# A change to a kernel

A Trainium2 kernel in Tile for eight cores. Each change is traced through the code before it is run; then its result is given, and at the end why.

## The inputs

From the reference program:

~~~python
kernel_name = 'mk_xattn_ffn_d1_seqx_r4_1e1269'
~~~

The reference program's inputs, by name, type and shape, before any split over the cores:

~~~text
x: bfloat16 [4, 512, 512]
ctx_512: bfloat16 [4, 512, 128]
L0_xattn_W0: bfloat16 [8, 128, 64]
L0_xattn_a_self0: bfloat16 [8, 64]
L0_xattn_a_neigh0: bfloat16 [8, 64]
L0_xattn_b0: bfloat16 [8, 64]
L0_xattn_W1: bfloat16 [8, 512, 64]
L0_xattn_a_self1: bfloat16 [8, 64]
L0_xattn_a_neigh1: bfloat16 [8, 64]
L0_xattn_b1: bfloat16 [8, 64]
L0_ffn_gate_up_proj: bfloat16 [4, 512, 1024]
L0_ffn_down_proj: bfloat16 [4, 512, 512]
~~~

## The kernel

This version passes the check below.

~~~python
from concourse import bass, mybir
from concourse.libnrt import (
    TRN2_NUM_CORES_PER_NODE,
    PhysicalAddress,
    get_dma_mask_from_physical,
    logical_to_physical_core_id,
)
from concourse.masks import make_identity
BF = mybir.dt.bfloat16
F32 = mybir.dt.float32
ALU = mybir.AluOpType
ACTF = mybir.ActivationFunctionType
ENG = mybir.EngineType
H = 8
O = 64
MASKV = -10000000000.0
def input_shard_spec():
    pair = ("core_a", "core_b")
    return {"x": (pair, "hbm", None), "ctx_512": (pair, None, None)}
def _route(arm, dst_rank):
    logical = arm.logical
    target = logical - logical % 8 + dst_rank
    phys = logical_to_physical_core_id(target, arm.node_id_4, trn_type="TRN2")
    mask = get_dma_mask_from_physical(arm.pa.phys, phys)
    return PhysicalAddress.from_phys(phys), mask
def kernel(tc, ins, outs):
    nc = tc.nc
    PE, ACT, DVE, POOL, SP = nc.tensor, nc.scalar, nc.vector, nc.gpsimd, nc.sync
    ins = {k: v[tuple(slice(None) for _ in v.shape)] for k, v in ins.items()}
    x, ctx, out = ins["x"], ins["ctx_512"], outs[0]
    out = out[tuple(slice(None) for _ in out.shape)]
    with (
        tc.sbuf_pool(name="const", bufs=1) as cp,
        tc.sbuf_pool(name="work", bufs=2) as wp,
        tc.psum_pool(name="big", bufs=4) as pb,
        tc.psum_pool(name="tp", bufs=2) as pt,
        tc.psum_pool(name="acc", bufs=2) as pa,
    ):
        hT = cp.tile([128, 2, 4, 128], BF, name="hT")
        hTm = cp.tile([128, 2, 4, 128], BF, name="hTm")
        pieces = [(0, 0, slice(0, 512)), (0, 1, slice(0, 512)), (1, 0, slice(0, 512))]
        pieces += [(1, 1, slice(256 * k, 256 * k + 256)) for k in range(2)]
        gath = [
            cp.tile([128, 8, c.stop - c.start], BF, name="gath%d" % k)
            for k, (_, _, c) in enumerate(pieces)
        ]
        with tc.collective(
            replica_groups=[list(range(8))], shared_outs=[hTm[:]] + [g[:] for g in gath], sems=8
        ) as cc, tc.manual_schedule(
            engines={ENG.PE, ENG.Activation, ENG.DVE, ENG.Pool}
        ):
            ident = cp.tile([128, 128], BF, name="ident")
            make_identity(nc, ident[:])
            a_nat = [cp.tile([16, 2, O], BF, name="a_nat%d" % l) for l in range(2)]
            def load_a(l, eng):
                for k, nm in enumerate(("a_self", "a_neigh")):
                    eng.dma_start(a_nat[l][8 * k : 8 * k + 8, 0, :], ins["L0_xattn_%s%d" % (nm, l)])
            load_a(0, ACT)
            W0 = cp.tile([128, H, O], BF, name="W0")
            ACT.dma_start(W0[:], ins["L0_xattn_W0"].rearrange("h f o -> f h o"))
            hf = SP.snap(SP.partition_id() % 2)
            own, oth = hf * 256, 256 - hf * 256
            ctx_sb = cp.tile([128, 4, 128], BF, name="ctx_sb")
            for k, off in ((0, own), (1, oth)):
                SP.dma_start(
                    ctx_sb[64 * k : 64 * k + 64, :, :],
                    ctx[0, bass.ds(off, 256), :].rearrange("(g q) f -> g q f", q=4),
                )
            xm = cp.tile([128, 2, 2, 256], BF, name="xm")
            x_nat = cp.tile([128, 2, 512], BF, name="x_nat")
            xv = x[0].rearrange("(g b e) c -> e g b c", b=2, e=2)
            for k, off in ((0, own), (1, oth)):
                SP.dma_start(xm[:, :, k, :], xv[:, :, :, bass.ds(off, 256)])
            warm = cp.tile([128, 1], F32, name="warm")
            ACT.activation(warm[:], nc.const_aps.tensor(0.0, [128, 1], F32), ACTF.Exp)
            brow = cp.tile([128, 2, 512], BF, name="brow")
            DVE.memset(brow[:], 0.0)
            for l in range(2):
                SP.dma_start(
                    brow[0:1, l, :], ins["L0_xattn_b%d" % l].rearrange("h o -> (h o)").unsqueeze(0)
                )
            W1 = cp.tile([128, 4, H, O], BF, name="W1")
            for kc in range(4):
                SP.dma_start(
                    W1[:, kc],
                    ins["L0_xattn_W1"][:, 128 * kc : 128 * kc + 128, :].rearrange("h f o -> f h o"),
                )
            for e2 in range(2):
                SP.dma_start(x_nat[64 * e2 : 64 * e2 + 64, :, :], xv[e2])
            Wgu = cp.tile([128, 4, 4, 1024], BF, name="Wgu")
            Wd = cp.tile([128, 4, 4, 512], BF, name="Wd")
            for e in range(4):
                SP.dma_start(
                    Wgu[:, e], ins["L0_ffn_gate_up_proj"][e].rearrange("(k p) d -> p k d", p=128)
                )
                SP.dma_start(
                    Wd[:, e], ins["L0_ffn_down_proj"][e].rearrange("(k p) d -> p k d", p=128)
                )
            wa0 = cp.tile([128, 128], BF, name="wa0")
            POOL.memset(wa0[:], 0.0)
            pm = cp.tile([128, 4], F32, name="pm")
            POOL.memset(pm[:], 0.0)
            for lo, c, val in ((32, 0, 0.2), (0, 1, 1.0), (0, 2, 0.2), (32, 3, 1.0)):
                POOL.memset(pm[lo : lo + 8, c : c + 1], val)
            amask = cp.tile([128, 4, 2, 8], BF, name="amask")
            POOL.memset(amask[:], 0.0)
            for h2 in range(2):
                for c in range(4):
                    POOL.memset(amask[64 * h2 : 64 * h2 + 64, c, :, 2 * c + h2], 1.0)
            mhalf = cp.tile([128, 2], F32, name="mhalf")
            POOL.memset(mhalf[:], -0.5)
            feat = [cp.tile([128, 4, H, O + 1], BF, name="feat%d" % l) for l in range(2)]
            POOL.memset(feat[0][:, :, :, O : O + 1], 1.0)
            load_a(1, POOL)
            wa1 = cp.tile([128, 4, 128], BF, name="wa1")
            POOL.memset(wa1[:], 0.0)
            POOL.memset(feat[1][:, :, :, O : O + 1], 1.0)
            dmask = cp.tile([128, 8], BF, name="dmask")
            DVE.tensor_tensor(dmask[:], ident[:, 0:8], ident[:, 32:40], op=ALU.add)
            first = ident[:, 0:1].to_broadcast([128, 128])
            def wt(W):
                WT_ps = pt.tile([128, 4, 128], BF, name="WT_ps", tag="tp")
                for c in range(4):
                    PE.transpose(
                        WT_ps[:, c, :], W[:, 2 * c : 2 * c + 2, :].rearrange("p h o -> p (h o)"), ident[:]
                    )
                return WT_ps
            def wt_out(WT_ps, evac):
                WT = wp.tile([128, 4, 128], BF, name="WT")
                evac(WT[:], WT_ps[:])
                return WT
            def times_a(WT, l):
                wa_ps = pa.tile([128, 16], F32, name="wa_ps", tag="acc")
                for c in range(4):
                    PE.matmul(wa_ps[:], WT[:, c, :], A[l][:, c, :], start=c == 0, stop=c == 3)
                return wa_ps
            def wa_out(wa_ps, wa):
                DVE.tensor_copy(
                    wa[:, 0:64].rearrange("p (s k) -> p s k", s=2)[:, :, 0:8],
                    wa_ps[:].rearrange("p (s k) -> p s k", s=2),
                )
            def rstd_of(mv, name):
                rstd = cp.tile([128, 1], F32, name=name + "_rstd")
                ve = cp.tile([128, 1], F32, name=name + "_ve")
                DVE.tensor_scalar(ve[:], mv[:, 1:2], 1e-5, None, op0=ALU.add)
                POOL.tensor_tensor(rstd[:], ve[:], mhalf[:, 0:1], op=ALU.pow)
                return rstd
            M = cp.tile([128, 2, 512], F32, name="M")
            mst = {}
            def mask_part(b, k):
                if b not in mst:
                    mst[b] = wp.tile([128, 2, 6], F32, name="ln1_st")
                DVE.bn_stats(mst[b][:, k, :], xm[:, b, k, :])
            def mask_coef(b, between=lambda: None):
                mv = wp.tile([128, 2], F32, name="ln1_mv")
                nmean = wp.tile([128, 1], F32, name="nmean")
                ve = wp.tile([128, 1], F32, name="ln1_ve")
                ma = cp.tile([128, 1], F32, name="ma%d" % b)
                mb = cp.tile([128, 1], F32, name="mb%d" % b)
                DVE.bn_aggr(mv[:], mst[b][:].rearrange("p a s -> p (a s)"))
                between()
                DVE.tensor_scalar(ve[:], mv[:, 1:2], 1e-5, 1.0 / (MASKV * MASKV), op0=ALU.add, op1=ALU.mult)
                POOL.tensor_tensor(ma[:], ve[:], mhalf[:, 0:1], op=ALU.pow)
                DVE.tensor_scalar(nmean[:], mv[:, 0:1], -1.0, None, op0=ALU.mult)
                return nmean, ma, mb
            def mask(b, coef, engs):
                nmean, ma, mb = coef
                DVE.tensor_scalar(mb[:], ma[:], nmean[:], MASKV, op0=ALU.mult, op1=ALU.add)
                for eng, k, g0, g1 in engs:
                    eng.tensor_scalar(
                        M[:, b, 256 * k : 256 * k + 256].rearrange("p (q g) -> p g q", q=4)[:, g0:g1],
                        xm[:, b, k, :].rearrange("p (g q) -> p g q", q=4)[:, g0:g1],
                        ma[:], mb[:], op0=ALU.mult, op1=ALU.add,
                    )
            def project(l, pieces, pool=pt, tag="tp"):
                f_ps = pool.tile([128, 512], F32, name="f_ps", tag=tag)
                for k, (wgt, mv) in enumerate(pieces):
                    PE.matmul(f_ps[:], wgt, mv, start=k == 0, stop=False)
                PE.matmul(f_ps[:], first, brow[:, l, :], start=False, stop=True)
                return f_ps
            def project_out(l, jc, f_ps, evac=ACT.copy):
                evac(feat[l][:, jc, :, 0:O], f_ps[:].rearrange("p (h o) -> p h o", h=H))
            rhs = [cp.tile([128, 512], BF, name="rhs%d" % l) for l in range(2)]
            lhs = [cp.tile([128, 2, H, 128], BF, name="lhs%d" % l) for l in range(2)]
            sb = [cp.tile([128, 2, 128], BF, name="sb%d" % l) for l in range(2)]
            def make_rhs(l, c0, r_ps, eng=DVE):
                n = r_ps.shape[-1]
                dst = rhs[l][:, c0 : c0 + n]
                if eng is ACT:
                    ACT.activation(dst, r_ps, ACTF.Identity, bias=pm[:, 1:2], scale=pm[:, 0:1])
                else:
                    DVE.tensor_scalar(dst, r_ps, pm[:, 0:1], pm[:, 1:2], op0=ALU.mult, op1=ALU.add)
            def make_sb(l, b, r_ps, eng=DVE):
                if eng is ACT:
                    ACT.activation(
                        sb[l][:, b, :], r_ps, ACTF.Identity, bias=pm[:, 3:4], scale=pm[:, 2:3]
                    )
                else:
                    DVE.tensor_scalar(
                        sb[l][:, b, :], r_ps, pm[:, 2:3], pm[:, 3:4], op0=ALU.mult, op1=ALU.add
                    )
            def make_lhs(l, b, h0, h1, eng):
                eng.tensor_tensor(
                    lhs[l][:, b, h0:h1, :],
                    sb[l][:, b, :].unsqueeze(1).to_broadcast([128, h1 - h0, 128]),
                    dmask[:, h0:h1].unsqueeze(2).to_broadcast([128, h1 - h0, 128]),
                    op=ALU.mult,
                )
            class Attention:
                def __init__(self, l, pre, out):
                    self.l, self.pre, self.out = l, pre, out
                    self.zt, self.Rt, self.pt_, self.ot = {}, {}, {}, {}
                    self.pTs, self.pTp, self.vx = {}, {}, {}
                def z(self, i, k):
                    b, hp = divmod(i, 4)
                    z_ps = self.zt[i, k] = pb.tile([128, 512], F32, name="z_ps", tag="big")
                    PE.matmul(
                        z_ps[:], lhs[self.l][:, b, 2 * hp + k, :], rhs[self.l][:], start=True, stop=True
                    )
                def relu(self, i, k):
                    R = self.Rt[i, k] = wp.tile([128, 512], BF, name="R", bufs=4)
                    ACT.activation(R[:], self.zt[i, k][:], ACTF.Relu, scale=4.0)
                def add(self, i, k):
                    PE.matmul(
                        self.zt[i, k][:], ident[:], self.Rt[i, k][:],
                        start=False, stop=True, skip_group_check=True,
                    )
                def soft(self, i, k):
                    ne = wp.tile([128, 512], F32, name="ne", bufs=4)
                    nm = wp.tile([128, 1], F32, name="nm", bufs=6)
                    DVE.tensor_tensor_reduce(
                        ne[:], self.zt[i, k][:], M[:, i // 4, :], scale=-1.0, scalar=3.0e38,
                        op0=ALU.add, op1=ALU.min, accum_out=nm[:],
                    )
                    p = self.pt_[i, k] = wp.tile([128, 512], BF, name="p", bufs=4)
                    ACT.activation(p[:], ne[:], ACTF.Exp, bias=nm[:], scale=-1.0)
                def trans(self, i, k):
                    if k == 0:
                        self.pTp[i] = pt.tile([128, 2, 4, 128], BF, name="pT_ps", tag="tp")
                        self.pTs[i] = wp.tile([128, 2, 4, 128], BF, name="pT", bufs=2)
                    for jc in range(4):
                        PE.transpose(
                            self.pTp[i][:, k, jc, :], self.pt_[i, k][:, 128 * jc : 128 * jc + 128], ident[:]
                        )
                def evac(self, i, ks=slice(0, 2)):
                    DVE.tensor_copy(self.pTs[i][:, ks], self.pTp[i][:, ks])
                def mul(self, i, k):
                    if k == 0 and (i >= 6 or i % 2 == 0):
                        o_ps = pa.tile([128, 4, O + 1], F32, name="o_ps", tag="acc")
                        self.ot[i] = o_ps[:, 0:2]
                        if i < 6:
                            self.ot[i, "pair"] = o_ps
                            self.ot[i + 1] = o_ps[:, 2:4]
                    pT = self.pTs[i, k] if i == 7 else self.pTs[i][:, k]
                    for jc in range(4):
                        PE.matmul(
                            self.ot[i][:, k, :], pT[:, jc, :],
                            feat[self.l][:, jc, 2 * (i % 4) + k, :], start=jc == 0, stop=jc == 3,
                        )
                def norm(self, i, n, between=lambda: None):
                    o = self.ot[i, "pair"] if n == 2 else self.ot[i]
                    rinv = wp.tile([128, 4], F32, name="rinv", bufs=4)[:, 0 : 2 * n]
                    v = wp.tile([128, 4, O], F32, name="v", bufs=4)[:, 0 : 2 * n]
                    ex = wp.tile([128, 4, O], F32, name="ex", bufs=4)[:, 0 : 2 * n]
                    DVE.reciprocal(rinv, o[:, :, O])
                    between()
                    DVE.tensor_tensor(
                        v, o[:, :, 0:O], rinv.unsqueeze(2).to_broadcast([128, 2 * n, O]), op=ALU.mult
                    )
                    self.vx[i] = [v, ex]
                    if i < 4:
                        self.side(i, n)
                def side(self, i, n):
                    self.vx[i].append(self.pre(i // 4, slice(2 * (i % 4), 2 * (i % 4) + 2 * n), self.vx[i][0]))
                def expo(self, i):
                    ACT.activation(self.vx[i][1], self.vx[i][0], ACTF.Exp)
                def elu(self, i, n):
                    v, ex, t = self.vx[i]
                    self.out(i // 4, slice(2 * (i % 4), 2 * (i % 4) + 2 * n), t, ex)
                def start(self, fill):
                    for k in range(2):
                        self.z(0, k)
                        self.relu(0, k)
                    for k in range(2):
                        self.z(1, k)
                    for k in range(2):
                        self.add(0, k)
                    fill()
                def step(self, i, fill=lambda where: None):
                    self.relu(i + 1, 0)
                    self.soft(i, 0)
                    if i >= 4 and i % 2 == 0:
                        self.expo(i - 4)
                    fill("a")
                    self.relu(i + 1, 1)
                    self.soft(i, 1)
                    if i >= 1:
                        self.trans(i - 1, 1)
                    if i >= 2:
                        self.mul(i - 2, 0)
                        self.mul(i - 2, 1)
                    self.add(i + 1, 0)
                    if i + 2 < 8:
                        self.z(i + 2, 0)
                    if i >= 1:
                        self.evac(i - 1)
                    if i >= 3 and i % 2 == 1:
                        self.norm(i - 3, 2)
                    if i >= 4 and i % 2 == 0:
                        self.elu(i - 4, 2)
                    fill("m")
                    self.trans(i, 0)
                    if i + 2 < 8:
                        self.z(i + 2, 1)
                    self.add(i + 1, 1)
                    fill("c")
                def last(self, fill):
                    self.soft(7, 0)
                    fill("a")
                    self.soft(7, 1)
                    self.trans(6, 1)
                    self.mul(5, 0)
                    self.mul(5, 1)
                    self.evac(6)
                    fill("b")
                    t7, s7 = [], []
                    for k in range(2):
                        t7.append(pt.tile([128, 4, 128], BF, name="pT_ps7", tag="tp"))
                        s7.append(wp.tile([128, 4, 128], BF, name="pT7"))
                        self.pTs[7, k] = s7[k]
                        for jc in range(4):
                            PE.transpose(
                                t7[k][:, jc, :], self.pt_[7, k][:, 128 * jc : 128 * jc + 128], ident[:]
                            )
                        if k == 0:
                            ACT.copy(s7[0][:], t7[0][:])
                            self.norm(4, 2)
                            self.side(4, 2)
                            fill("t")
                    ACT.copy(s7[1][:], t7[1][:])
                    self.expo(4)
                    self.mul(6, 0)
                    self.mul(6, 1)
                    fill("m6")
                    self.norm(6, 1)
                    self.mul(7, 0)
                    self.mul(7, 1)
                    self.expo(6)
                    fill("e6")
                    self.norm(7, 1, lambda: self.side(6, 1))
                    fill("c")
                    self.expo(7)
                    self.side(7, 1)
                    self.elu(6, 1)
                    self.elu(4, 2)
                    fill("d")
                    self.elu(7, 1)
                    fill("e")
            zero = cp.tile([128, 512], BF, name="zero")
            DVE.memset(zero[:], 0.0)
            def heat(n, pool=pb, tag="big"):
                h_ps = pool.tile([128, 512], F32, name="h_ps", tag=tag)
                for _ in range(n):
                    PE.matmul(h_ps[:], zero[:, 0:128], zero[:], start=True, stop=True)
            A = [cp.tile([128, 4, 16], BF, name="A%d" % l) for l in range(2)]
            def a_in(l):
                DVE.tensor_copy(a_nat[l][:, 1, :], a_nat[l][:, 0, :])
            def a_trans(l, pool=pt, tag="tp"):
                aT_ps = pool.tile([128, 16], BF, name="aT_ps", tag=tag)
                PE.transpose(aT_ps[:], a_nat[l][:].rearrange("p d o -> p (d o)"), ident[0:16, 0:16])
                return aT_ps
            def make_A(l, aT_ps):
                aT = wp.tile([128, 16], BF, name="aT")
                DVE.tensor_copy(aT[:], aT_ps[:])
                DVE.tensor_tensor(
                    A[l][:],
                    amask[:].rearrange("p c s h -> p c (s h)"),
                    aT[:].unsqueeze(1).to_broadcast([128, 4, 16]),
                    op=ALU.mult,
                )
            a_in(0)
            heat(6)
            WT0 = wt_out(wt(W0), ACT.copy)
            aT0 = a_trans(0, pa, "acc")
            make_A(0, aT0)
            cT_ps = pt.tile([128, 4, 128], BF, name="cT_ps", tag="tp")
            for q in range(4):
                PE.transpose(cT_ps[:, q, :], ctx_sb[:, q, :], ident[:])
            ctxT = cp.tile([128, 2, 4, 64], BF, name="ctxT")
            DVE.tensor_copy(
                ctxT[:].rearrange("p t q g -> p q t g"),
                cT_ps[:].rearrange("p q (t g) -> p q t g", t=2),
            )
            heat(1)
            cflat = ctxT[:].rearrange("p t q g -> p (t q g)")
            W0f = W0[:].rearrange("p h o -> p (h o)")
            def feat0(jc):
                return project(0, [(cflat[:, 128 * jc : 128 * jc + 128], W0f)], pa, "acc")
            wa_out(times_a(WT0, 0), wa0[:])
            heat(1)
            rs_ps = pt.tile([128, 256], F32, name="rs_ps", tag="tp")
            PE.matmul(rs_ps[:], wa0[:], cflat[:, 0:256], start=True, stop=True)
            rn_ps = pa.tile([128, 512], F32, name="rn_ps", tag="acc")
            PE.matmul(rn_ps[:], wa0[:], cflat, start=True, stop=True)
            mask_part(0, 0)
            make_sb(0, 0, rs_ps[:, 0:128])
            make_rhs(0, 0, rn_ps[:], ACT)
            heat(4)
            mask_part(0, 1)
            make_lhs(0, 0, 0, 1, DVE)
            mc0 = mask_coef(0, lambda: make_lhs(0, 0, 1, 2, DVE))
            make_lhs(0, 0, 2, 4, DVE)
            mask(0, mc0, ((DVE, 0, 0, 64), (POOL, 1, 32, 64), (DVE, 1, 0, 32)))
            make_sb(0, 1, rs_ps[:, 128:256])
            make_lhs(0, 0, 4, 8, POOL)
            hb = [cp.tile([128, H, O], BF, name="hb%d" % b) for b in range(2)]
            def pre0(b, hs, v):
                n = hs.stop - hs.start
                t = wp.tile([128, 4, O], F32, name="et", bufs=6)[:, 0:n]
                eng = POOL if n == 4 else DVE
                eng.tensor_scalar(t, v, 0.0, -1.0, op0=ALU.max, op1=ALU.add)
                return t
            def out0(b, hs, t, ex):
                if b == 0:
                    POOL.tensor_scalar(ex, ex, 1.0, None, op0=ALU.min)
                    POOL.tensor_tensor(hb[b][:, hs, :], ex, t, op=ALU.add)
                else:
                    DVE.scalar_tensor_tensor(hb[b][:, hs, :], ex, 1.0, t, op0=ALU.min, op1=ALU.add)
            at0 = Attention(0, pre0, out0)
            fp0 = {}
            def start0():
                fp0[0] = feat0(0)
                fp0[1] = feat0(1)
            at0.start(start0)
            hh = (hT, hTm)
            W1f = [W1[:, kc].rearrange("p h o -> p (h o)") for kc in range(4)]
            hTp = {}
            def h_trans(b, kcs):
                if b not in hTp:
                    hTp[b] = pt.tile([128, 4, 128], BF, name="hT_ps", tag="tp")
                hflat = hb[b][:].rearrange("p h o -> p (h o)")
                for kc in kcs:
                    PE.transpose(hTp[b][:, kc, :], hflat[:, 128 * kc : 128 * kc + 128], ident[:])
            def h_out(b):
                DVE.tensor_copy(hT[:, b], hTp[b][:])
            def send_h(b):
                for arm in tc.SwitchCoreId([ENG.Pool], n=4 * TRN2_NUM_CORES_PER_NODE):
                    r = arm.logical % 8
                    to, mask = _route(arm, r ^ 1)
                    cc.remote_dma(
                        hTm[:, b], hT[:, b], remote_sem=cc.sems[b],
                        pid=to.pnc, routing_id=to.rid, dma_engine_mask=mask,
                    )
                cc.wait_inc(cc.sems[b], 16, acquire=[hTm[:, b]])
            def rows1(t, b):
                r_ps = pb.tile([128, 128], F32, name="r_ps1", tag="big")
                for kc in range(4):
                    PE.matmul(
                        r_ps[:], wa1[:, kc, :], hh[t][:, b, kc, :], start=kc == 0, stop=kc == 3
                    )
                return r_ps
            def rows1_out(t, b, r_ps, eng=DVE):
                make_rhs(1, 256 * t + 128 * b, r_ps[:], eng)
            def feat1(t, b, **kw):
                return project(1, [(hh[t][:, b, kc, :], W1f[kc]) for kc in range(4)], **kw)
            def feat1_part(t, b, ks, f_ps=None):
                if f_ps is None:
                    f_ps = pa.tile([128, 512], F32, name="f_ps", tag="acc")
                for k in ks:
                    if k < 4:
                        PE.matmul(f_ps[:], hh[t][:, b, k, :], W1f[k], start=k == 0, stop=False)
                    else:
                        PE.matmul(f_ps[:], first, brow[:, 1, :], start=False, stop=True)
                return f_ps
            def feat1_out(t, b, f_ps):
                project_out(1, 2 * t + b, f_ps)
            WTp, WT1, wap, keep = {}, {}, {}, {}
            def fill0(i):
                def fill(where):
                    if where == "a":
                        if i == 0:
                            project_out(0, 0, fp0[0])
                            make_lhs(0, 1, 0, 4, POOL)
                        if i == 1:
                            project_out(0, 2, fp0[2])
                            make_lhs(0, 1, 4, 8, POOL)
                        if i == 2:
                            project_out(0, 3, fp0[3], DVE.tensor_copy)
                            mask(1, keep["mc"], ((POOL, 0, 0, 64), (POOL, 1, 0, 64)))
                        if 2 <= i < 6:
                            kc = i - 2
                            WT1[kc] = wt_out(WTp[kc], ACT.copy if kc % 2 else DVE.tensor_copy)
                        if 3 <= i < 7:
                            wa_out(wap[i - 3], wa1[:, i - 3, :])
                    if where == "c":
                        if i < 2:
                            fp0[i + 2] = feat0(i + 2)
                            mask_part(1, i)
                        if i == 0:
                            project_out(0, 1, fp0[1], DVE.tensor_copy)
                            a_in(1)
                            keep["aT"] = a_trans(1)
                            heat(1)
                        if i == 1:
                            make_A(1, keep["aT"])
                            keep["mc"] = mask_coef(1)
                        if 2 <= i < 6:
                            wap[i - 2] = times_a(WT1[i - 2], 1)
                        if 1 <= i < 5:
                            WTp[i - 1] = wt(W1[:, i - 1])
                return fill
            for i in range(7):
                at0.step(i, fill0(i))
            on_big = dict(pool=pb, tag="big")
            def last0(where):
                if where == "b":
                    h_trans(0, (0, 1, 2, 3))
                if where == "t":
                    h_out(0)
                    send_h(0)
                if where == "m6":
                    keep["r00"] = rows1(0, 0)
                    make_sb(1, 0, keep["r00"][:], ACT)
                if where == "e6":
                    rows1_out(0, 0, keep["r00"], ACT)
                if where == "c":
                    keep["f00"] = feat1(0, 0, **on_big)
                if where == "d":
                    feat1_out(0, 0, keep["f00"])
                    h_trans(1, (0, 1, 2))
                if where == "e":
                    h_trans(1, (3,))
                    h_out(1)
                    rows1_out(1, 0, rows1(1, 0), ACT)
            at0.last(last0)
            make_lhs(1, 0, 0, 4, POOL)
            send_h(1)
            make_lhs(1, 0, 4, 8, POOL)
            on_acc = dict(pool=pa, tag="acc")
            f10 = feat1_part(1, 0, range(0, 2))
            r01 = rows1(0, 1)
            feat1_part(1, 0, range(2, 4), f10)
            rows1_out(0, 1, r01)
            rows1_out(1, 1, rows1(1, 1))
            feat1_part(1, 0, range(4, 5), f10)
            feat1_out(1, 0, f10)
            make_sb(1, 1, r01[:])
            make_lhs(1, 1, 0, 4, POOL)
            make_lhs(1, 1, 4, 8, POOL)
            f01 = feat1_part(0, 1, range(0, 1))
            x2 = cp.tile([128, 2, 512], F32, name="x2")
            xm1 = cp.tile([128, 2, 512], F32, name="xm1")
            obuf = cp.tile([128, 2, 512], BF, name="obuf")
            st2 = [cp.tile([128, n, 6], F32, name="st2_%d" % n) for n in (2, 4)]
            def pre1(b, hs, v):
                n = hs.stop - hs.start
                t = wp.tile([128, 4, O], F32, name="et", bufs=6)[:, 0:n]
                xs = xm1[:, b, 64 * hs.start : 64 * hs.stop].rearrange("p (h o) -> p h o", h=n)
                if n == 4:
                    POOL.tensor_scalar(t, v, 0.0, None, op0=ALU.max)
                    POOL.tensor_tensor(t, t, xs, op=ALU.add)
                else:
                    DVE.scalar_tensor_tensor(t, v, 0.0, xs, op0=ALU.max, op1=ALU.add)
                return t
            def out1(b, hs, t, ex):
                cols = slice(64 * hs.start, 64 * hs.stop)
                ef, tf = ex.rearrange("p h o -> p (h o)"), t.rearrange("p h o -> p (h o)")
                if b == 0 and hs.start == 0:
                    POOL.tensor_scalar(ef, ef, 1.0, None, op0=ALU.min)
                    POOL.tensor_tensor(x2[:, b, cols], ef, tf, op=ALU.add)
                else:
                    DVE.scalar_tensor_tensor(x2[:, b, cols], ef, 1.0, tf, op0=ALU.min, op1=ALU.add)
            def stats1(b, cols):
                w = (256, 128)[b]
                for c in range(cols.start, cols.stop, w):
                    DVE.bn_stats(st2[b][:, c // w, :], x2[:, b, c : c + w])
            xT, yp, gu, th, it, mvr, xnt = {}, {}, {}, {}, {}, {}, {}
            def ffn_stats(b):
                mv2 = wp.tile([128, 2], F32, name="mv2")
                DVE.bn_aggr(mv2[:], st2[b][:].rearrange("p a s -> p (a s)"))
                mvr[b] = (mv2, rstd_of(mv2, "ln2_%d" % b))
            def ffn_xn(b):
                mv2, rstd2 = mvr[b]
                xnt[b] = wp.tile([128, 512], BF, name="xn")
                if b == 0:
                    sh = wp.tile([128, 1], F32, name="sh")
                    POOL.tensor_tensor(sh[:], mv2[:, 0:1], rstd2[:], op=ALU.mult)
                    POOL.tensor_scalar(sh[:], sh[:], -1.0, 0.0, op0=ALU.mult, op1=ALU.add)
                    POOL.tensor_scalar(
                        xnt[b][:], x2[:, b, :], rstd2[:], sh[:], op0=ALU.mult, op1=ALU.add
                    )
                else:
                    for cols in (slice(0, 256), slice(256, 512)):
                        DVE.tensor_scalar(
                            xnt[b][:, cols], x2[:, b, cols], mv2[:, 0:1], rstd2[:],
                            op0=ALU.subtract, op1=ALU.mult,
                        )
            def ffn_norm(b):
                xT_ps = pt.tile([128, 4, 128], BF, name="xT_ps", tag="tp")
                for kc in range(4):
                    PE.transpose(xT_ps[:, kc, :], xnt[b][:, 128 * kc : 128 * kc + 128], ident[:])
                xT[b] = wp.tile([128, 4, 128], BF, name="xT")
                ACT.copy(xT[b][:], xT_ps[:])
            def ffn_gu(b, e2, part):
                e = 2 * b + e2
                gu[b, e2, part] = pb.tile([128, 256], F32, name="gu_ps", tag="big")
                for d in range(4):
                    for kc in range(4):
                        PE.matmul(
                            gu[b, e2, part][:, 64 * d : 64 * d + 64],
                            Wgu[:, e, kc, 512 * part + 128 * d : 512 * part + 128 * d + 128],
                            xT[b][:, kc, 64 * e2 : 64 * e2 + 64],
                            start=kc == 0, stop=kc == 3,
                        )
                if part == 0:
                    th[b, e2] = wp.tile([128, 256], F32, name="th", bufs=4)
                    ACT.activation(th[b, e2][:], gu[b, e2, 0][:], ACTF.Tanh, scale=0.5)
            def ffn_act(b, e2, part):
                t, g = th[b, e2], gu[b, e2, part]
                if part == 0:
                    DVE.scalar_tensor_tensor(
                        t[:], t[:], 1.0, g[:], op0=ALU.add, op1=ALU.mult
                    )
                else:
                    it[b, e2] = wp.tile([128, 256], BF, name="it", bufs=4)
                    DVE.scalar_tensor_tensor(
                        it[b, e2][:], t[:], 0.5, g[:], op0=ALU.mult, op1=ALU.mult
                    )
            def ffn_down(b, e2, cols=slice(0, 512)):
                e = 2 * b + e2
                y_ps = pa.tile([128, 512], F32, name="y_ps", tag="acc")
                yp[b, e2] = y_ps[64 * e2 : 64 * e2 + 64, cols]
                for kc in range(4):
                    PE.matmul(
                        yp[b, e2], it[b, e2][:, 64 * kc : 64 * kc + 64], Wd[:, e, kc, cols],
                        start=kc == 0, stop=kc == 3,
                    )
            def ffn_out(b, e2, cols=slice(0, 512)):
                ps = slice(64 * e2, 64 * e2 + 64)
                DVE.tensor_tensor(obuf[ps, b, cols], yp[b, e2], x2[ps, b, cols], op=ALU.add)
            ov2 = out.rearrange("b (hf g bl e) c -> bl e g (b hf) c", hf=2, bl=2, e=2)
            def own_out(b, e2):
                ps = slice(64 * e2, 64 * e2 + 64)
                ACT.dma_start(ov2[b][e2][:, 0:1, :], obuf[ps, b : b + 1, :])
            sent = cc.sems[7]
            def gather(piece):
                b, e2, cols = pieces[piece]
                ps = slice(64 * e2, 64 * e2 + 64)
                sem, g = cc.sems[2 + piece], gath[piece]
                for arm in tc.SwitchCoreId([ENG.Pool, ENG.SP], n=4 * TRN2_NUM_CORES_PER_NODE):
                    r = arm.logical % 8
                    masks, most = _gather_masks(arm)
                    if r == 0:
                        cc.wait_inc(sem, 7 * most, acquire=[g[ps, :, :]])
                        SP.dma_start(ov2[b][e2][:, 1:8, cols], g[ps, 1:8, :])
                    else:
                        to = _route(arm, 0)[0]
                        parts = most // bin(masks[r]).count("1")
                        w = (cols.stop - cols.start) // parts
                        for k in range(parts):
                            cc.remote_dma(
                                g[ps, r, w * k : w * k + w],
                                obuf[ps, b, cols.start + w * k : cols.start + w * k + w],
                                remote_sem=sem, pid=to.pnc, routing_id=to.rid,
                                dma_engine_mask=masks[r], local_sem=sent,
                            )
                        cc.wait_inc(
                            sent, most, acquire_for_writing=[obuf[ps, b, cols]],
                            block_collective=piece == len(pieces) - 1,
                        )
            at1 = Attention(1, pre1, out1)
            POOL.tensor_scalar(xm1[:], x_nat[:], 1.0, -1.0, op0=ALU.mult, op1=ALU.add)
            at1.start(lambda: feat1_part(0, 1, range(1, 2), f01))
            def fill1(i):
                def fill(where):
                    if where == "m" and i == 0:
                        feat1_part(0, 1, range(2, 4), f01)
                    if where == "c" and i == 0:
                        feat1_part(0, 1, range(4, 5), f01)
                        keep["f11"] = feat1_part(1, 1, range(0, 2))
                    if where == "a" and i == 1:
                        project_out(1, 1, f01, DVE.tensor_copy)
                    if where == "m" and i == 1:
                        feat1_part(1, 1, range(2, 4), keep["f11"])
                    if where == "c" and i == 1:
                        feat1_part(1, 1, range(4, 5), keep["f11"])
                    if where == "a" and i == 2:
                        project_out(1, 3, keep["f11"], DVE.tensor_copy)
                    if where == "c" and i == 5:
                        stats1(0, slice(0, 256))
                return fill
            for i in range(7):
                at1.step(i, fill1(i))
            def last1(where):
                if where == "a":
                    stats1(0, slice(256, 512))
                    ffn_stats(0)
                if where == "b":
                    heat(2, pa, "acc")
                    ffn_xn(0)
                if where == "t":
                    heat(2)
                if where == "m6":
                    ffn_norm(0)
                if where == "d":
                    for e2 in range(2):
                        ffn_gu(0, e2, 0)
                        ffn_gu(0, e2, 1)
                    heat(3, pt, "tp")
            at1.last(last1)
            stats1(1, slice(256, 384))
            stats1(1, slice(0, 256))
            stats1(1, slice(384, 512))
            ffn_stats(1)
            ffn_act(0, 0, 0)
            ffn_act(0, 1, 0)
            ffn_act(0, 0, 1)
            ffn_down(0, 0)
            ffn_xn(1)
            ffn_norm(1)
            ffn_act(0, 1, 1)
            ffn_down(0, 1)
            ffn_out(0, 0)
            gather(0)
            ffn_gu(1, 0, 0)
            ffn_gu(1, 0, 1)
            ffn_out(0, 1)
            gather(1)
            ffn_act(1, 0, 0)
            ffn_act(1, 0, 1)
            ffn_gu(1, 1, 0)
            ffn_gu(1, 1, 1)
            own_out(0, 0)
            own_out(0, 1)
            ffn_down(1, 0)
            ffn_act(1, 1, 0)
            ffn_act(1, 1, 1)
            ffn_out(1, 0)
            gather(2)
            own_out(1, 0)
            for k in range(2):
                ffn_down(1, 1, pieces[3 + k][2])
                ffn_out(1, 1, pieces[3 + k][2])
                gather(3 + k)
            own_out(1, 1)
def _gather_masks(arm):
    base = arm.logical - arm.logical % 8
    phys = [logical_to_physical_core_id(base + r, arm.node_id_4, trn_type="TRN2") for r in range(8)]
    masks = [get_dma_mask_from_physical(p, phys[0]) for p in phys]
    return masks, max(bin(m).count("1") for m in masks[1:])
~~~

## The check

Each version is built for the chip and then run in the instruction-level simulator with its race detector on. The run must end, and the outputs must be finite and agree with the reference within bounds. A version can fail by a data race, a semaphore race, a deadlock, NaN or inf, wrong values, a read of memory that it has not written, or a refusal by the build. The simulator fills memory that was never written with NaN and refuses most reads of bytes that still belong to an earlier tile. Tile gives a tile its slot at its first write; tiles of one tag take their slots in the order in which the code first writes them, while other ready work may be reordered; a deadlock over slots is found when the kernel is built.

## Change 1, to the kernel above

~~~diff
--- before.py
+++ after.py
@@ -141,9 +141,7 @@
                 )
             def rstd_of(mv, name):
                 rstd = cp.tile([128, 1], F32, name=name + "_rstd")
-                ve = cp.tile([128, 1], F32, name=name + "_ve")
-                DVE.tensor_scalar(ve[:], mv[:, 1:2], 1e-5, None, op0=ALU.add)
-                POOL.tensor_tensor(rstd[:], ve[:], mhalf[:, 0:1], op=ALU.pow)
+                POOL.tensor_scalar(rstd[:], mv[:, 1:2], 1e-5, -0.5, op0=ALU.add, op1=ALU.pow)
                 return rstd
             M = cp.tile([128, 2, 512], F32, name="M")
             mst = {}
~~~

### Trace

1. The diff has one hunk, in `rstd_of`. The [128,1] F32 `const` tile `ve` (named `name + "_ve"`) goes, with the DVE add that wrote it and the Pool `tensor_tensor` pow that read it. One Pool `tensor_scalar` replaces them: it reads `mv[:, 1:2]`, adds 1e-5, raises to -0.5 and writes `rstd[:]`. No PSUM bank, explicit semaphore, pool tag or other shape is touched.

2. Where is `rstd_of` used? The only call is `mvr[b] = (mv2, rstd_of(mv2, "ln2_%d" % b))` in `ffn_stats`, which runs twice: b=0 in `last1("a")`, b=1 after `at1.last(last1)`. `mask_coef` has its own `ve` from `wp` under the name `ln1_ve`, and its own pow with `mhalf[:, 0:1]`, so it does not change. `mhalf` keeps its memset and that reader.

3. Are the bytes of `mv[:, 1:2]` written before the new read? `DVE.bn_aggr(mv2[:], st2[b][:].rearrange("p a s -> p (a s)"))` writes both columns of the [128,2] tile just before the call. For b=0, `st2[0]` is [128,2,6]: `stats1(0, slice(0, 256))` writes chunk 0 in `fill1(5)` and `stats1(0, slice(256, 512))` writes chunk 1 in `last1("a")`. For b=1, `st2[1]` has four chunks of 128 columns: 256:384 fills chunk 2, 0:256 fills chunks 0 and 1, 384:512 fills chunk 3. All are filled before `ffn_stats(1)`.

4. Does the removed DVE instruction take a needed wait with it? Formerly DVE went `bn_aggr`, add, and Pool then waited on the add. Now Pool reads `mv2` directly, a read after write across engines. `mv2` is a tile and Tile tracks its accesses, so the Pool instruction receives a wait on `bn_aggr`. `manual_schedule` fixes the engines' order here; no line turns the tile dependencies off, and the old pow on Pool already relied on the same kind of DVE-to-Pool edge.

5. Can the order make a cycle? At b=0 Pool's new instruction waits for `bn_aggr`, which waits for `x2[:, 0, :]`. Columns 0:256 come from `out1` on Pool, `elu(0, 2)` in step 4, earlier in Pool's stream. Columns 256:512 come from `out1(0, ...)` with `hs.start` 4 on DVE in step 6, whose `t` came from Pool in `norm(2, 2)` of step 5. All stand earlier. At b=1 the DVE elu work precedes the statistics, and the Pool `t` for item 4 is written in `side(4, 2)`, again earlier. The old pow sat at the same place in Pool's stream behind the same chain, so no new edge points backward.

6. Is the slot of `mv2` affected? `mv2` is in `wp` with bufs=2 and is first written twice in all, so no slot is reused and the new Pool reader delays no release. In `const`, two small tiles disappear, so space only shrinks.

7. Is the operand form legal on Pool? Input and output are SBUF F32 of shape [128,1], and no PSUM is named, which the Trainium skill's PSUM page forbids for GpSimd. The two scalars are immediates. Two-op `POOL.tensor_scalar` with immediates appears at `POOL.tensor_scalar(sh[:], sh[:], -1.0, 0.0, op0=ALU.mult, op1=ALU.add)`, and pow on Pool appears in `mask_coef`. The combination, pow as op1 of a Pool `tensor_scalar`, is printed nowhere, and the Trainium skill does not say whether it is accepted. No printed line speaks against it; this remains the open question.

8. Are the values the same? Old: (var + 1e-5) in fp32, then to the power of an fp32 -0.5. New: op0 before op1, the same formula. The variance is at least 0 up to rounding, so the base is positive and no NaN arises. The order of arguments is scalar1=1e-5 with add, scalar2=-0.5 with pow; neither is reversed.

9. Are later readers of `rstd` still ordered? For b=0, `sh` and `xn` read it on Pool. The Trainium skill's GPSIMD page warns that consecutive Pool instructions do not synchronise cores, but each core owns 16 partitions, and these instructions use partition p's scalar for partition p. The pow-to-`sh` Pool pair was already present and its dependency is tracked. For b=1 DVE reads `rstd2[:]` with a tracked cross-engine wait.

10. Weighing: data, order, slots and arithmetic close. The riskiest new access is Pool's read of `mv[:, 1:2]`, closed by the tracked dependency on `DVE.bn_aggr(mv2[:], ...)`. The remaining risk is a build refusal of pow in that instruction form. The forecast is a pass.

Verdict before the run: it passes the check (chance of passing: 77 in 100).

### Result

The version was refused by the build.

~~~text
AssertionError: tensor_scalar on nc.gpsimd: op0=add and op1=pow must each be one of bypass, add, subtract, mult, max, min, is_equal, is_gt, is_ge, is_le, is_lt, the Pool engine's TENSOR_SCALAR op set (neuron-cc: NCC_IXCG966 "Instruction engine check failed (Pool)"; a bit-vector op pair is a Vector-engine-only form there, NCC_IBIR766). not_equal and the bit-vector ops run on nc.vector.tensor_scalar; divide, pow, mod and abs_max on neither engine's tensor_scalar
~~~

## Trying a fix

The message refuses op0=add with op1=pow in a `tensor_scalar` on Pool. It comes from change 1's line `POOL.tensor_scalar(rstd[:], mv[:, 1:2], 1e-5, -0.5, op0=ALU.add, op1=ALU.pow)`. Step 7 left this combination open. The listed op set contains add but not pow, and the message says that pow runs on neither engine's `tensor_scalar`, so moving the line to DVE would not help. A repair can supply the power as a Pool `tensor_tensor` with `mhalf[:, 0:1]`, the form in `mask_coef`. The add can stay on Pool and write `rstd`, so the DVE add and the tile `ve` stay removed. No other printed `tensor_scalar` names pow.

~~~diff
--- before.py
+++ after.py
@@ -142,5 +142,6 @@
             def rstd_of(mv, name):
                 rstd = cp.tile([128, 1], F32, name=name + "_rstd")
-                POOL.tensor_scalar(rstd[:], mv[:, 1:2], 1e-5, -0.5, op0=ALU.add, op1=ALU.pow)
+                POOL.tensor_scalar(rstd[:], mv[:, 1:2], 1e-5, None, op0=ALU.add)
+                POOL.tensor_tensor(rstd[:], rstd[:], mhalf[:, 0:1], op=ALU.pow)
                 return rstd
             M = cp.tile([128, 2, 512], F32, name="M")
~~~

Both instructions now have forms that the passing kernel uses on Pool: a one-operation `tensor_scalar` with `None`, and a `tensor_tensor` pow with `mhalf`. The new risk is the in-place power on `rstd`. It reads and writes the same [128, 1] elements, as `POOL.tensor_tensor(t, t, xs, op=ALU.add)` does on `t`, and Tile tracks the dependency. No tile is added, and the arithmetic equals the original. A pass is very likely. Chance of passing: 95 in 100.

The patched version passed the check.

The pass confirms that Pool takes the add alone as a `tensor_scalar` and the power as an in-place `tensor_tensor` on `rstd`. The patch cures the fault for the check, though the patched version was not run on a chip. It gives up the single fused instruction, while the DVE add and the tile `ve` stay removed. The printed code shows no other place to mend.

## Why change 1 failed

An operation is accepted per instruction and per engine. The build's assertion states that rule while the instruction is being built, so no order of events, slot or value enters into it. Before the change, `DVE.tensor_scalar(ve[:], mv[:, 1:2], 1e-5, None, op0=ALU.add)` did only the add, and the power was a Pool `tensor_tensor` whose exponent came from the tile filled by `POOL.memset(mhalf[:], -0.5)`.

On a chip. The build refuses this version, so no program exists and nothing reaches a chip.

The trace in hindsight. Step 7 reached the deciding question and wrote "No printed line speaks against it; this remains the open question", and step 10 then forecast a pass with it unsettled. The form was pieced together from two facts: a two-op `POOL.tensor_scalar` exists with mult and add, and pow exists on Pool as `tensor_tensor`. That an op legal in one instruction is legal in another was assumed.

The printed code gave a hint but no proof. Both pows go through `POOL.tensor_tensor` with a tile `mhalf` kept only to hold -0.5. In `mask_coef` the DVE `tensor_scalar` before the pow already uses two ops, add and mult, yet the pow is left to Pool. Every Pool `tensor_scalar` in the passing kernel uses only max, min, add or mult.

Steps 3 to 5 hold on the data and the order, but they do not bear on the refusal. The patched version keeps the direct Pool read of `mv[:, 1:2]` that step 4 examined, and it passed.

To carry over. When a change moves an op into another instruction or onto another engine, check the op against that instruction's own op set on that engine; an op being accepted in one Pool instruction, as pow is in `tensor_tensor`, does not show that it is accepted in another.
